# Decoder layer with attention, quantised context product and routed low-rank experts

A Trainium2 kernel in raw Bass, and a series of changes to it. Each change is traced through the code, then its result is given.

The kernel runs one decoder layer over 512 tokens in four tiles of 128, with one instruction block per engine and hand-placed semaphores. The sync engine streams weights into the four `raw` slots; ScalarE rounds them into `w_hi`, and VectorE or GPSIMD forms the remainder in `w_lo`, so TensorE can sum the hi and lo products into PSUM banks such as `p_flat` and `acc`. Self-attention over 32 heads is followed by a quantised product with the context and by a feed-forward step with a base matrix and routed low-rank experts. On VectorE, `later` hands out counts of the semaphore `chain`, `done` waits for a count, and `link` does both. The router keeps eight of fifteen softmax weights per token, folds them into `gate` and `hw`, and the results are added to `x_res` and stored.

## The inputs

The reference program's inputs, by name, type and shape:

~~~text
x: float32 [2, 256, 512]
ctx_4096: float32 [2, 512, 512]
L0_attn_Wq: float32 [512, 4096]
L0_attn_bq: float32 [4096]
L0_attn_Wk: float32 [512, 4096]
L0_attn_bk: float32 [4096]
L0_attn_Wv: float32 [512, 4096]
L0_attn_bv: float32 [4096]
L0_attn_Wo: float32 [4096, 512]
L0_attn_bo: float32 [512]
L0_attn_gq: float32 [4096]
L0_attn_gk: float32 [4096]
L0_xattn_x1_scale: float32 [1]
L0_xattn_x1_zp: float32 [1]
L0_xattn_x2_scale: float32 [1]
L0_xattn_x2_zp: float32 [1]
L0_ffn_base_W: float32 [512, 512]
L0_ffn_base_b: float32 [512]
L0_ffn_router_W: float32 [15, 512]
L0_ffn_router_b: float32 [15]
L0_ffn_A: float32 [8, 16, 512]
L0_ffn_B: float32 [8, 512, 16]
L0_ffn_expert_map: int32 [15]
~~~

## The kernel

This version passes the check below. Parts that the changes do not touch are left out, as marked.

~~~python
from contextlib import ExitStack
import concourse.bass as bass
from concourse import mybir
F32 = mybir.dt.float32
F32R = mybir.dt.float32r
BF16 = mybir.dt.bfloat16
I32 = mybir.dt.int32
ALU = mybir.AluOpType
ACT = mybir.ActivationFunctionType
AX = mybir.AxisListType
P = 128
B, S, D = 2, 256, 512
T = B * S
NT = T // P
NC = D // P
SKV = 512
NH, DH = 32, 128
NP = NH // 2
NS = 2 * NH
PW = 2 * DH
INNER = NH * DH
NE, RK, NR = 8, 16, 15
RA = P + NR + 1
EPS_LN, EPS_RMS = 1e-5, 1e-6
ROUND = 12582912.0
WARM_UP = 10
MID = 128.0
QMIN, QMAX = 0.0, 255.0
U1 = 2 * NH
def decoder_layer(nc, x, ctx_t, wk, wq, wv, wo, bk, bq, bv, bo, gk, gq, qscal, ra_w, base_b, router_b, bm_w,
                  expert_map, out):
    st = ExitStack()
    with st:
        def sem(name):
            return st.enter_context(nc.semaphore(name))
        def bank(name, shape, dt=F32):
            return st.enter_context(nc.psum_tensor(name, shape, dt))
        base = (nc.sbuf_base + 63) // 64 * 64
        top = [base]
        def place(name, shape, dt, at=None):
            size = {F32: 4, F32R: 4, BF16: 2, I32: 4}[dt]
            for n in shape[1:]:
                size *= n
            if at is None:
                at = top[0]
                top[0] += (size + 31) // 32 * 32
            return nc.alloc_sbuf_tensor_at(name, shape, dt, offset=at), at
        def here(name, shape, dt, at=None):
            return place(name, shape, dt, at)[0]
        xnt_hi = here("xnt_hi", [P, NC, T], F32R)
# ... lines 51 to 100 left out
        KS = T * 4
# ... lines 102 to 107 left out
        ctx_kept = nc.dram_tensor("ctx_kept", (P, B * NC, SKV), BF16, kind="Internal").ap()
# ... lines 109 to 234 left out
        x3_hi_done = sem("x3_hi_done")
        x3_lo_done = sem("x3_lo_done")
        low_rank_ready = sem("low_rank_ready")
        max_taken = sem("max_taken")
        router_exp_done = sem("router_exp_done")
        experts_marked = sem("experts_marked")
        hw_done = sem("hw_done")
        hwt_ready = sem("hwt_ready")
        hwt_hi_done = sem("hwt_hi_done")
        hwt_lo_done = sem("hwt_lo_done")
        y_ready = sem("y_ready")
        out_done = sem("out_done")
        def last_halves():
            return [p_flat[NT - 1][:, 0:PW], acc[1][:, 0:PW]]
        def out_parts():
            whole = [(t, slice(0, D), p_flat[t]) for t in range(NT - 1)]
            return whole + [(NT - 1, slice(g * PW, (g + 1) * PW), half) for g, half in enumerate(last_halves())]
        def peeled(n, first, end):
            return isinstance(n, int) and first <= n < end
        def head(a, h):
            return a[:, bass.ds(h, 1), :].rearrange("p a t -> p (a t)")
        def column(a, h):
            return a[:, bass.ds(h, 1)]
        def parts(n):
            return [w[:, n, 0:NC * DH].rearrange("p (c n) -> p c n", c=NC) for w in (w_hi, w_lo)]
        def pair_parts(n):
            return [w[:, n, :].rearrange("p (c n) -> p c n", c=NC) for w in (w_hi, w_lo)]
        block = st.enter_context(nc.Block())
        @block.sync
        def _(sp):
# ... lines 265 to 268 left out
            for dst, src in ((bk_c, bk), (bq_c, bq), (bv_c, bv), (g_c, gk), (gq_c, gq)):
                sp.dma_start(dst[:], src).then_inc(const_landed, 16)
            def load_heads(w, i, before):
                for r in range(4):
                    sp.wait_ge(w_lo_dve, before + 4 * i + r - 3)
                    sp.dma_start(raw[:, r, :], w[bass.ds(4 * i + r, 1)].rearrange("a p n -> (a p) n")
                                 ).then_inc(w_landed[r], 16)
# ... lines 276 to 289 left out
            def load_wv(pair, c, n):
                sp.dma_start(raw[:, n, :], wv[bass.ds(2 * pair + c, 1)].rearrange("a p n -> (a p) n")
                             ).then_inc(w_landed[n], 16)
            def load_wo(h):
                sp.dma_start(raw[:, 1, :], wo[bass.ds(h, 1)].rearrange("a p n -> (a p) n")
                             ).then_inc(w_landed[1], 16)
            for n in range(4):
                sp.wait_ge(w_lo_dve, U1 - 3 + n if n < 2 else U1 + n - 1)
                load_wv(n // 2, n % 2, n % 2)
            def pair_loads(p):
                for j in range(3 if peeled(p, NP - 1, NP) else 4):
                    if peeled(p, 0, 1) and j < 2:
                        sp.wait_ge(w_lo_dve, U1 + 3 + j)
                    else:
                        sp.wait_ge(w_lo_pool, 4 * p + j - 1)
                    if j % 2:
                        load_wo(2 * p + j // 2)
                    else:
                        load_wv(p + 2, j // 2, 0)
# ... lines 309 to 316 left out
            sp.dma_start(bm_f[:], bm_w).then_inc(bm_landed, 16)
            sp.dma_start(bb_b[:], base_b.partition_broadcast(P)).then_inc(base_b_landed, 16)
            sp.dma_start(rb_b[:], router_b.partition_broadcast(P)).then_inc(router_b_landed, 16)
            sp.dma_start(em_i[:], expert_map.partition_broadcast(P)).then_inc(map_landed, 16)
            pair_loads(11)
            sp.wait_ge(scores_ready, 2 * 22)
            sp.wait_ge(ctx_kept_out, 16)
            sp.dma_start(ctx_q[:], ctx_kept).then_inc(ctx_back, 16)
            for p in range(12, NP - 1):
                pair_loads(p)
            sp.dma_start(wo_last_f[:], wo[NH - 1]).then_inc(wo_last_landed, 16)
            pair_loads(NP - 1)
            for n, (t, cols, y) in enumerate(out_parts()):
                sp.wait_ge(out_done, n + 1)
                sp.dma_start(out[t][:, cols], xn[:, t, cols]).then_inc(stored, 16)
            sp.wait_ge(stored, 16 * (NT + 1))
        def column_sums(pe, b):
            if b == 0:
                pe.wait_ge(ctx_back, 16)
                pe.wait_ge(ones_b_made, 1)
            for c in range(NC):
                mm = pe.matmul(p_flat[1 + b], ones_b[:], ctx_q[:, b * NC + c, :], start=(c == 0), stop=(c == NC - 1))
            mm.then_inc(col_sums_ready, 1)
        def add_column_part(pe, t):
            pe.wait_ge(linear_done, t + 1)
            pe.matmul(acc[t][:], ident[:], corr[:, t // 2, :], start=False, stop=True, skip_group_check=True)
        def transpose_q1(pe, t):
            pe.wait_ge(q1_done, t + 1)
            if t >= 2:
                pe.wait_ge(scaled_done, t - 1)
            for c in range(NC):
                mm = pe.transpose(p_flat[2 + t % 2].bitcast(BF16)[:, c * P:(c + 1) * P],
                                  q1[:, t, c * P:(c + 1) * P], ident_b[:])
            mm.then_inc(q1t_ready, 1)
        def quant_product(pe, t):
            pe.wait_ge(q1t_out, t + 1)
            for c in range(NC):
                pe.matmul(p_flat[t % 2], q1t[:, t, c, :], ctx_q[:, t // 2 * NC + c, :], start=(c == 0),
                          stop=(c == NC - 1))
            for c in range(NC):
                mm = pe.matmul(p_flat[2 + t % 2][:, 511:512], q1t[:, t, c, :], ones_b[:, 0:1],
                               start=(c == 0), stop=(c == NC - 1))
            mm.then_inc(product_ready, 1)
        def transpose_x3(pe, t):
            pe.wait_ge(x3_normed, t + 1)
            for c in range(NC):
                mm = pe.transpose(acc[t][:, c * P:(c + 1) * P], xn[:, t, c * P:(c + 1) * P], ident[:])
            mm.then_inc(x3t_ready, 1)
        def low_rank(pe, t):
            pe.wait_ge(x3_lo_done, t + 1)
            if t == 0:
                pe.wait_ge(rab_lo_done, 1)
            hi = ra_hi[:].rearrange("p (c n) -> p c n", c=NC)
            lo = ra_lo[:].rearrange("p (c n) -> p c n", c=NC)
            tt = slice(t * P, (t + 1) * P)
            dst = acc[t][:, 0:RA]
            for c in range(NC):
                pe.matmul(dst, xnt_hi[:, c, tt], hi[:, c, :], start=(c == 0), stop=False)
                pe.matmul(dst, xnt_hi[:, c, tt], lo[:, c, :], start=False, stop=False)
                mm = pe.matmul(dst, xnt_lo[:, c, tt], hi[:, c, :], start=False, stop=(c == NC - 1))
            mm.then_inc(low_rank_ready, 1)
        def base_out(pe, t):
            tt = slice(t * P, (t + 1) * P)
            if t == 0:
                pe.wait_ge(w_lo_pool, NS - 1)
                pe.wait_ge(scaled_done, NT)
            if t < NT - 1:
                groups = [(p_flat[t].rearrange("p (g n) -> p g n", g=2), slice(0, 2))]
            else:
                groups = [(half, slice(g, g + 1)) for g, half in enumerate(last_halves())]
            for dst, g in groups:
                for c in range(NC):
                    hi, lo = [w[:, g, c * PW:(c + 1) * PW] for w in (w_hi, w_lo)]
                    pe.matmul(dst, xnt_hi[:, c, tt], hi, start=(c == 0), stop=False, skip_group_check=True)
                    pe.matmul(dst, xnt_hi[:, c, tt], lo, start=False, stop=False, skip_group_check=True)
                    pe.matmul(dst, xnt_lo[:, c, tt], hi, start=False, stop=False, skip_group_check=True)
        @block.tensor
        def _(pe):
            pe.wait_ge(consts_made, 1)
            for n in range(WARM_UP):
                pe.matmul(p_flat[0][:, 0:P], ident[:], ones[:], start=True, stop=True)
            for t in range(NT):
                pe.wait_ge(ln_done, t + 1)
                for c in range(NC):
                    mm = pe.transpose(acc[t][:, c * P:(c + 1) * P], xin[:, t, c * P:(c + 1) * P], ident[:])
                mm.then_inc(xt_ready, 1)
            def project(i, r, before):
                u = before + 4 * i + r
                n = r % 2
                pe.wait_ge(w_lo_dve, u + 1)
                if not peeled(u, 0, 2):
                    pe.wait_ge(squared, u - 1)
                hi, lo = parts(n)
                for c in range(NC):
                    pe.matmul(p_flat[2 + n], hi[:, c, :], xnt_hi[:, c, :], start=(c == 0), stop=False)
                    pe.matmul(p_flat[2 + n], lo[:, c, :], xnt_hi[:, c, :], start=False, stop=False)
                    if not peeled(u, 0, 1):
                        mm = pe.matmul(p_flat[2 + n], hi[:, c, :], xnt_lo[:, c, :], start=False,
                                       stop=(c == NC - 1))
                if peeled(u, 0, 1):
                    pe.wait_ge(xt_lo, NT)
                    for c in range(NC):
                        mm = pe.matmul(p_flat[2 + n], hi[:, c, :], xnt_lo[:, c, :], start=False,
                                       stop=(c == NC - 1))
                mm.then_inc(proj_ready, 1)
            def sum_squares(sums, dst, n):
                pe.wait_ge(summed, n)
                for t in range(NT):
                    mm = pe.matmul(dst[:, t:t + 1], sums[:, t * P:(t + 1) * P], ones[:, 0:1],
                                   start=True, stop=True)
                mm.then_inc(ssq_ready, 1)
            pe.wait_ge(xt_hi, NT)
            for r in range(4):
                project(0, r, 0)
            with pe.Fori(1, NH // 4 - 1) as i:
                for r in range(4):
                    project(i, r, 0)
            for r in range(4):
                pe.wait_ge(xb_lo_done, r + 1)
                for part in (xb_hi, xb_lo):
                    mm = pe.matmul(acc[r][:], ident_r[:], part[:, r, :], start=(part is xb_hi), stop=False,
                                   skip_group_check=True)
                mm.then_inc(xb_added, 1)
                project(NH // 4 - 1, r, 0)
            project(0, 0, NH)
            project(0, 1, NH)
            sum_squares(acc_k, p_flat[0], NH)
            project(0, 2, NH)
            project(0, 3, NH)
            pe.wait_ge(diag_made, NT)
            pe.matmul(p_flat[1], ones[:], diag[:].rearrange("p t n -> p (t n)"), start=True, stop=True
                      ).then_inc(rkb_ready, 1)
            with pe.Fori(1, NH // 4) as i:
                for r in range(4):
                    project(i, r, NH)
            def scores(h, b):
                s = 2 * h + b
                if b == 0:
                    pe.wait_ge(kq_lo, 2 * h + 2)
                if not peeled(s, 0, 1):
                    pe.wait_ge(exp_done, 2 * s)
                kb = slice(b * S, (b + 1) * S)
                for a in range(2):
                    qa = slice(b * S + a * P, b * S + (a + 1) * P)
                    pe.matmul(p_s[:, a, :], q_hi[:, qa], k_hi[:, kb], start=True, stop=False)
                    pe.matmul(p_s[:, a, :], q_lo[:, qa], k_hi[:, kb], start=False, stop=False)
                    mm = pe.matmul(p_s[:, a, :], q_hi[:, qa], k_lo[:, kb], start=False, stop=True)
                mm.then_inc(scores_ready, 1)
            def transpose_probs(s, b):
                pe.wait_ge(p_normed, s + 1)
                for m in range(2):
                    for a in range(2):
                        mm = pe.transpose(p_t[:, m, a * P:(a + 1) * P],
                                          probs[:, b, a, m * P:(m + 1) * P], ident[:])
                mm.then_inc(pt_ready, 1)
# ... lines 472 to 573 left out
            transpose_x3(pe, 3)
            low_rank(pe, 2)
            low_rank(pe, 3)
            base_out(pe, 1)
            base_out(pe, 2)
            pe.wait_ge(hw_done, 1)
            for t in range(NT):
                mm = pe.transpose(acc[0][:, t * P:(t + 1) * P], hw[:, t, :], ident[:])
            mm.then_inc(hwt_ready, 1)
            base_out(pe, 3)
            pe.wait_ge(rab_lo_done, 2)
            pe.wait_ge(hwt_lo_done, 1)
            for t, cols, y in out_parts():
                pe.matmul(y, hwt_hi[:, t, :], bm_hi[:, cols], start=False, stop=False, skip_group_check=True)
                pe.matmul(y, hwt_lo[:, t, :], bm_hi[:, cols], start=False, stop=False, skip_group_check=True)
                pe.matmul(y, hwt_hi[:, t, :], bm_lo[:, cols], start=False, stop=True, skip_group_check=True
                          ).then_inc(y_ready, 1)
        @block.scalar
        def _(act):
            def weights_hi(i, r, before, landed):
                u = before + 4 * i + r
                act.wait_ge(w_landed[r], 16 * (landed + i + 1))
                if not peeled(u, 0, 2):
                    act.wait_ge(proj_ready, u - 1)
                act.copy(w_hi[:, r % 2, 0:NC * DH], raw[:, r, :]).then_inc(w_hi_done, 1)
            def take(i, r, before, dst, bias):
                u = before + 4 * i + r
                act.wait_ge(proj_ready, u + 1)
# ... lines 602 to 641 left out
            def pair_weights_hi(n, buf, half_, landed):
                act.wait_ge(w_landed[n], 16 * (NH // 2 + landed))
                act.copy(w_hi[:, buf, half_ * 512:(half_ + 1) * 512], raw[:, n, :]).then_inc(w_hi_done, 1)
            def split_k_hi(h):
                act.copy(k_hi[:], head(k_all, h)).then_inc(kq_hi, 1)
            def split_q_hi(h):
                act.copy(q_hi[:], head(q_all, h)).then_inc(kq_hi, 1)
            def v_half_hi(pair, e, par):
                act.wait_ge(v_ready, 2 * pair + e + 1)
                act.copy(v_hi[:, par, 2 * e:2 * e + 2, :], p_v[:]).then_inc(v_hi_done, 1)
            def exps(h, b):
                s = 2 * h + b
                act.wait_ge(nb_done, s + 1)
                for a in range(2):
                    act.activation(probs[:, b, a, :], p_s[:, a, :], ACT.Exp, bias=nbias[:, b, a:a + 1],
                                   scale=rq_t[:, 2 * b + a:2 * b + a + 1], accum_out=rsum[:, b, a:a + 1]
                                   ).then_inc(exp_done, 1)
# ... lines 659 to 672 left out
            def column_part(b):
                act.wait_ge(col_sums_ready, b + 1)
                act.activation(corr[:, b, :], p_flat[1 + b], ACT.Identity, scale=qc[:, 3:4], bias=qc[:, 6:7]
                               ).then_inc(col_part_done, 1)
            def last_out_hi(b):
                act.wait_ge(pv_done, NS - 1 + b)
                cols = slice(b * S, (b + 1) * S)
                act.activation(o_last_hi[:, cols], (p_o[:] if b == 0 else p_flat[0])[:, cols], ACT.Identity,
                               bias=bv_c[:, NH - 1:NH]).then_inc(o_hi_done, 1)
# ... lines 682 to 726 left out
            act.wait_ge(bm_landed, 16)
            act.copy(bm_hi[:], bm_f[:]).then_inc(rab_hi_done, 1)
            last_out_hi(1)
            column_part(0)
            column_part(1)
            def linear(t):
                act.wait_ge(coef_ready, t // 2 + 1)
                act.activation(xn[:, t, :], acc[t][:], ACT.Identity, scale=cs[:, t:t + 1], bias=cb[:, t:t + 1]
                               ).then_inc(linear_done, 1)
            def q1_out(t):
                act.wait_ge(q1t_ready, t + 1)
                act.copy(q1t[:, t, :, :].rearrange("p c n -> p (c n)"), p_flat[2 + t % 2].bitcast(BF16)[:, 0:D]
                         ).then_inc(q1t_out, 1)
            def scaled(t):
                act.wait_ge(product_ready, t + 1)
                act.activation(rsd[:, t:t + 1], p_flat[2 + t % 2][:, 511:512], ACT.Copy, scale=qc[:, 5:6]
                               ).then_inc(row_part_done, 1)
                act.wait_ge(row_part_done, t + 1)
                act.activation(xn[:, t, :], p_flat[t % 2], ACT.Identity, scale=qc[:, 2:3], bias=rsd[:, t:t + 1]
                               ).then_inc(scaled_done, 1)
            def normalise(t):
                act.wait_ge(coef_ready, 3 + t)
                act.activation(xn[:, t, :], x_res[:, t, :], ACT.Identity, scale=rstd[:, t:t + 1],
                               bias=cb[:, t:t + 1]).then_inc(x3_normed, 1)
            def x3_hi(t):
                act.wait_ge(x3t_ready, t + 1)
                act.copy(xnt_hi[:, :, t * P:(t + 1) * P], acc[t][:].rearrange("p (c n) -> p c n", c=NC)
                         ).then_inc(x3_hi_done, 1)
# ... lines 755 to 773 left out
            x3_hi(3)
            act.wait_ge(max_taken, 1)
            act.activation(pr[:], logit[:], ACT.Exp).then_inc(router_exp_done, 1)
            act.wait_ge(hwt_ready, 1)
            act.copy(hwt_hi[:].rearrange("p t n -> p (t n)"), acc[0][:]).then_inc(hwt_hi_done, 1)
        @block.gpsimd
        def _(pool):
# ... lines 781 to 795 left out
            def add_square(i, r, before, sums):
                u = before + 4 * i + r
                pool.wait_ge(squared, u + 1)
                if not peeled(u, 0, 1):
                    pool.wait_ge(summed, u)
                pool.tensor_tensor(sums[:], sums[:], square[:, r % 2, :], ALU.add).then_inc(summed, 1)
            for r in range(4):
                add_square(0, r, 0, acc_k)
# ... lines 804 to 810 left out
            with pool.Fori(1, NH // 4) as i:
                for r in range(4):
                    add_square(i, r, NH, acc_q)
            def chunk_lo(dst, hi, slot, n):
                pool.wait_ge(w_hi_done, U1 + n + 1)
                pool.tensor_tensor(dst, raw[:, slot, :], hi, ALU.subtract).then_inc(w_lo_pool, 1)
            def pair_chunk_lo(buf, half_, slot, n):
                cols = slice(half_ * 512, (half_ + 1) * 512)
                chunk_lo(w_lo[:, buf, cols], w_hi[:, buf, cols], slot, n)
            def split_kq_lo(h):
                pool.wait_ge(kq_hi, 2 * h + 1)
                pool.tensor_tensor(k_lo[:], head(k_all, h), k_hi[:], ALU.subtract).then_inc(kq_lo, 1)
                pool.wait_ge(kq_hi, 2 * h + 2)
                pool.tensor_tensor(q_lo[:], head(q_all, h), q_hi[:], ALU.subtract).then_inc(kq_lo, 1)
            pool.wait_ge(ssq_out, 2)
            pool.tensor_tensor(rq_t[:], ssq[:], mhalf[:], ALU.pow).then_inc(rms_done, 1)
            def mark_experts():
                pool.wait_ge(map_landed, 16)
                pool.tensor_copy(emf[:], em_i[:]).then_inc(made, 1)
                pool.wait_ge(made, 6)
                for e in range(NE):
                    ins = pool.tensor_scalar(onehot[:, e, :], emf[:], float(e), None, ALU.is_equal)
                ins.then_inc(experts_marked, 1)
            def split_low_rank():
                pool.wait_ge(rab_hi_done, 1)
                pool.tensor_tensor(ra_lo[:], ra_f[:], ra_hi[:], ALU.subtract).then_inc(rab_lo_done, 1)
                pool.wait_ge(rab_hi_done, 2)
                pool.tensor_tensor(bm_lo[:], bm_f[:], bm_hi[:], ALU.subtract).then_inc(rab_lo_done, 1)
            def pair(p, par, last=False):
                for j in range(4):
                    h = 2 * p + j // 2
                    if j % 2 == 0 and not (last and j == 2):
                        split_kq_lo(h + 1)
                    if last and j == 3:
                        split_low_rank()
                        break
                    if last and j == 2:
                        pool.wait_ge(wo_last_hi_done, 1)
                        pool.tensor_tensor(wo_last_lo[:], wo_last_f[:], wo_last_hi[:], ALU.subtract
# ... lines 850 to 856 left out
            pair(0, 0)
            with pool.Fori(0, (NP - 6) // 2) as i:
                pair(2 * i + 1, 1)
                pair(2 * i + 2, 0)
            for p in range(NP - 5, NP - 1):
                pair(p, p % 2)
            pair(NP - 1, 1, last=True)
            for g in range(2):
                pool.wait_ge(var_ready, g + 1)
                pool.tensor_tensor(rstd[:, 2 * g:2 * g + 2], vare[:, 2 * g:2 * g + 2], mhalf[:, 0:2], ALU.pow
                                   ).then_inc(rstd_ready, 1)
            mark_experts()
            for t in range(NT):
                pool.wait_ge(var_ready, 3 + t)
                pool.tensor_tensor(rstd[:, t:t + 1], vare[:, t:t + 1], mhalf[:, 0:1], ALU.pow).then_inc(rstd_ready, 1)
            pool.wait_ge(base_b_landed, 16)
            pool.wait_ge(x3_normed, NT)
            for t in range(NT):
                pool.tensor_tensor(x_res[:, t, :], x_res[:, t, :], bb_b[:], ALU.add).then_inc(base_b_added, 1)
        @block.vector
        def _(dve):
            links = 0
            def link(ins):
                nonlocal links
                links += 1
                ins.then_inc(chain, 1)
                dve.wait_ge(chain, links)
            def later(ins):
                nonlocal links
                links += 1
                ins.then_inc(chain, 1)
                return links
            def done(n):
                dve.wait_ge(chain, n)
            def x_stats(t):
                dve.wait_ge(x_landed[t], 16)
                return later(dve.bn_stats(stats[:, t, :], xin[:, t, :]))
            def aggregate(t, n):
                done(n)
                return later(dve.bn_aggr(mv[:, t, :], stats[:, t, :]))
            def x_variance(t, n):
                done(n)
                dve.tensor_scalar(vare[:, t:t + 1], mv[:, t, 1:2], EPS_LN, None, ALU.add).then_inc(ln_var, 1)
            def normalise_x(t):
                dve.wait_ge(ln_rstd, t + 1)
                dve.tensor_scalar(xin[:, t, :], xin[:, t, :], mv[:, t, 0:1], rstd[:, t:t + 1],
                                  ALU.subtract, ALU.mult).then_inc(ln_done, 1)
            st0 = x_stats(0)
            st1 = x_stats(1)
# ... lines 906 to 918 left out
            normalise_x(3)
            def weights_lo(i, r, before):
                dve.wait_ge(w_hi_done, before + 4 * i + r + 1)
                n = r % 2
                dve.tensor_tensor(w_lo[:, n, 0:NC * DH], raw[:, r, :], w_hi[:, n, 0:NC * DH], ALU.subtract
                                  ).then_inc(w_lo_dve, 1)
            def norm_k(i, r):
                h = 4 * i + r
                dve.scalar_tensor_tensor(out=head(k_all, h), in0=head(k_all, h), scalar=column(g_c, h),
                                         in1=rkb[:], op0=ALU.mult, op1=ALU.mult).then_inc(k_normed, 1)
            weights_lo(0, 0, 0)
            for t in range(NT):
                dve.wait_ge(xt_hi, t + 1)
                tt = slice(t * P, (t + 1) * P)
                dve.tensor_tensor(xnt_lo[:, :, tt], acc[t][:].rearrange("p (c n) -> p c n", c=NC),
                                  xnt_hi[:, :, tt], ALU.subtract).then_inc(xt_lo, 1)
            for r in range(1, 4):
                weights_lo(0, r, 0)
# ... lines 937 to 950 left out
            def quantise_ctx(g, step):
                n = slice(2 * g, 2 * g + 2)
                c = ctx_f[:, n, :]
                if step == 0:
                    dve.wait_ge(ctx_landed[g], 16)
                    dve.tensor_scalar(c, c, qc[:, 1:2], qs_b[:, 3:4], ALU.mult, ALU.add).then_inc(ctx_step, 1)
                elif step == 1:
                    dve.wait_ge(ctx_step, 2 * g + 1)
                    dve.tensor_scalar(c, c, QMIN, QMAX, ALU.max, ALU.min).then_inc(ctx_step, 1)
                else:
                    dve.wait_ge(ctx_step, 2 * g + 2)
                    dve.tensor_scalar(ctx_k[:, n, :], c, ROUND, ROUND + MID, ALU.add, ALU.subtract
                                      ).then_inc(ctx_quantised, 1)
            def split_x(t, step):
                if step == 0:
                    dve.wait_ge(x_bo_landed, 16 * (NT + 1))
                    dve.tensor_tensor(xb[:, t, :], xb[:, t, :], bo_b[:], ALU.add).then_inc(xb_step, 1)
                elif step == 1:
                    dve.wait_ge(xb_step, 2 * t + 1)
                    dve.tensor_copy(xb_hi[:, t, :], xb[:, t, :]).then_inc(xb_step, 1)
                else:
                    dve.wait_ge(xb_step, 2 * t + 2)
                    dve.tensor_tensor(xb_lo[:, t, :], xb[:, t, :], xb_hi[:, t, :], ALU.subtract
                                      ).then_inc(xb_lo_done, 1)
# ... lines 975 to 980 left out
                            quant_constants()
                    elif n < 12:
                        quantise_ctx(n // 3, n % 3)
                    elif n < 24:
                        split_x(n // 3 - 4, n % 3)
            def mean_squares(src, n):
                dve.wait_ge(ssq_ready, n)
                dve.tensor_scalar(ssq[:], src[:, 0:NT], 1.0 / INNER, EPS_RMS, ALU.mult, ALU.add
                                  ).then_inc(ssq_out, 1)
            for r in range(3):
                weights_lo(0, r, NH)
            mean_squares(p_flat[0], 1)
            weights_lo(0, 3, NH)
            dve.wait_ge(rms_done, 1)
            for t in range(NT):
                dve.tensor_scalar(diag[:, t, :], ident[:], rk_t[:, t:t + 1], None, ALU.mult).then_inc(diag_made, 1)
            weights_lo(1, 0, NH)
            dve.wait_ge(rkb_ready, 1)
            link(dve.tensor_copy(rkb[:], p_flat[1]))
            normed = 0
            for u in range(5, NH):
                weights_lo(u // 4, u % 4, NH)
                for _ in range(2 if u % 5 == 3 else 1):
                    norm_k(normed // 4, normed % 4)
                    normed += 1
            assert normed == NH
            def slot_max(h, b):
                s = 2 * h + b
                dve.wait_ge(scores_ready, s + 1)
                dve.tensor_reduce(nmax[:, b, :], p_s[:], AX.X, ALU.max, negate=True).then_inc(max_done, 1)
                dve.wait_ge(max_done, s + 1)
                dve.tensor_tensor(nbias[:, b, :], nmax[:, b, :], rq_t[:, 2 * b:2 * b + 2], ALU.mult
                                  ).then_inc(nb_done, 1)
            def slot_norm(h, b):
                s = 2 * h + b
                dve.wait_ge(exp_done, 2 * s + 2)
                dve.reciprocal(rinv[:, b, :], rsum[:, b, :]).then_inc(rinv_done, 1)
                dve.wait_ge(rinv_done, s + 1)
                dve.tensor_scalar(probs[:, b, 0, :], probs[:, b, 0, :], rinv[:, b, 0:1], None, ALU.mult)
                dve.tensor_scalar(probs[:, b, 1, :], probs[:, b, 1, :], rinv[:, b, 1:2], None, ALU.mult
                                  ).then_inc(p_normed, 1)
            def v_half_lo(pair, e, par):
                dve.wait_ge(v_hi_done, 2 * pair + e + 1)
                dve.tensor_tensor(v_lo[:, par, 2 * e:2 * e + 2, :], p_v[:], v_hi[:, par, 2 * e:2 * e + 2, :],
                                  ALU.subtract).then_inc(v_lo_done, 1)
            def out_lo(h):
                dve.wait_ge(o_hi_done, h + 1)
                dve.scalar_tensor_tensor(out=o_lo[:], in0=p_o[:], scalar=column(bv_c, h), in1=o_hi[:],
                                         op0=ALU.add, op1=ALU.subtract).then_inc(o_lo_done, 1)
            def first_pairs_lo(n):
                dve.wait_ge(w_hi_done, U1 + n + 1)
                cols = slice(n % 2 * 512, n % 2 * 512 + 512)
                dve.tensor_tensor(w_lo[:, n // 2, cols], raw[:, n % 2, :], w_hi[:, n // 2, cols], ALU.subtract
                                  ).then_inc(w_lo_dve, 1)
            first_pairs_lo(0)
            first_pairs_lo(1)
            dve.wait_ge(kq_hi, 2)
            dve.tensor_tensor(k_lo[:], k_all[:, 0, :], k_hi[:], ALU.subtract).then_inc(kq_lo, 1)
            dve.tensor_tensor(q_lo[:], q_all[:, 0, :], q_hi[:], ALU.subtract).then_inc(kq_lo, 1)
            first_pairs_lo(2)
            v_half_lo(0, 0, 0)
# ... lines 1042 to 1047 left out
            def last_out_lo(b):
                dve.wait_ge(o_hi_done, NH + b)
                cols = slice(b * S, (b + 1) * S)
                dve.scalar_tensor_tensor(out=o_last_lo[:, cols], in0=(p_o[:] if b == 0 else p_flat[0])[:, cols],
                                         scalar=bv_c[:, NH - 1:NH], in1=o_last_hi[:, cols], op0=ALU.add,
                                         op1=ALU.subtract).then_inc(o_lo_done, 1)
            def pair(p, par, last=False):
                for j in range(4):
# ... lines 1056 to 1065 left out
                    dve.wait_ge(pt_hi_done, s + 1)
                    dve.tensor_tensor(pt_lo[:], p_t[:], pt_hi[:], ALU.subtract).then_inc(pt_lo_done, 1)
                    if not end:
                        slot_norm(h + b, 1 - b)
# ... lines 1070 to 1078 left out
            def pair_stats(g):
                for t in (2 * g, 2 * g + 1):
                    dve.wait_ge(x1_ready, t + 1)
                    n = later(dve.bn_stats(stats[:, t, :], acc[t][:]))
                return n
            def pair_variance(g, n):
                t0 = 2 * g
                done(n)
                later(dve.bn_aggr(mv[:, t0, :], stats[:, t0, :]))
                done(later(dve.bn_aggr(mv[:, t0 + 1, :], stats[:, t0 + 1, :])))
                dve.tensor_scalar(vare[:, t0:t0 + 2], mv[:, t0:t0 + 2, 1], EPS_LN, None, ALU.add
                                  ).then_inc(var_ready, 1)
            def pair_coefficients(g):
                a = slice(2 * g, 2 * g + 2)
                dve.wait_ge(rstd_ready, g + 1)
                link(dve.tensor_scalar(cs[:, a], rstd[:, a], qc[:, 0:1], None, ALU.mult))
                link(dve.tensor_tensor(cm[:, a], mv[:, a, 0], cs[:, a], ALU.mult))
                dve.tensor_scalar(cb[:, a], cm[:, a], -1.0, qs_b[:, 1:2], ALU.mult, ALU.add).then_inc(coef_ready, 1)
            def quantise(t0):
                n = [0, 0]
# ... lines 1099 to 1109 left out
            def second_sum(t):
                dve.wait_ge(scaled_done, t + 1)
                dve.tensor_tensor(x_res[:, t, :], acc[t][:], xn[:, t, :], ALU.add).then_inc(x2_done, 1)
            def stats3(t):
                dve.wait_ge(x2_done, t + 1)
                return later(dve.bn_stats(stats[:, t, :], x_res[:, t, :]))
            def variance3(t, n):
                done(n)
                link(dve.bn_aggr(mv[:, t, :], stats[:, t, :]))
                dve.tensor_scalar(vare[:, t:t + 1], mv[:, t, 1:2], EPS_LN, None, ALU.add).then_inc(var_ready, 1)
            def bias3(t):
                dve.wait_ge(rstd_ready, 3 + t)
                dve.scalar_tensor_tensor(out=cb[:, t:t + 1], in0=mv[:, t, 0:1], scalar=-1.0,
                                         in1=rstd[:, t:t + 1], op0=ALU.mult, op1=ALU.mult).then_inc(coef_ready, 1)
            def x3_lo(t):
                dve.wait_ge(x3_hi_done, t + 1)
                tt = slice(t * P, (t + 1) * P)
                dve.tensor_tensor(xnt_lo[:, :, tt], acc[t][:].rearrange("p (c n) -> p c n", c=NC),
                                  xnt_hi[:, :, tt], ALU.subtract).then_inc(x3_lo_done, 1)
            n = pair_stats(0)
            last_out_lo(1)
# ... lines 1131 to 1148 left out
            x3_lo(1)
            variance3(2, n2)
            second_sum(3)
            n3 = stats3(3)
            bias3(2)
            variance3(3, n3)
            bias3(3)
            x3_lo(2)
            x3_lo(3)
            dve.wait_ge(router_b_landed, 16)
            for t in range(NT):
                dve.wait_ge(low_rank_ready, t + 1)
                n = later(dve.tensor_tensor(logit[:, t, :], acc[t][:, P:P + NR], rb_b[:], ALU.add))
            done(n)
            def wide(a):
                return a.unsqueeze(2).to_broadcast([P, NT, NR])
            link(dve.tensor_reduce(fsm[:, 0:NT], logit[:], AX.X, ALU.max))
            dve.tensor_tensor(logit[:], logit[:], wide(fsm[:, 0:NT]), ALU.subtract).then_inc(max_taken, 1)
            dve.wait_ge(router_exp_done, 1)
            link(dve.tensor_reduce(fsm[:, NT:2 * NT], pr[:], AX.X, ALU.add))
            link(dve.reciprocal(fsm[:, 2 * NT:3 * NT], fsm[:, NT:2 * NT]))
            link(dve.tensor_tensor(pr[:], pr[:], wide(fsm[:, 2 * NT:3 * NT]), ALU.mult))
            for t in range(NT):
                n = later(dve.max(out=top8[:, t, :], in_=pr[:, t, :]))
            done(n)
            for t in range(NT):
                n = later(dve.match_replace(out=cut[:, t, :], in_to_replace=top8[:, t, :], in_values=pr[:, t, :],
                                            imm_value=-1.0))
            done(n)
            link(dve.scalar_tensor_tensor(out=kept[:], in0=cut[:], scalar=0.0, in1=pr[:],
                                          op0=ALU.is_lt, op1=ALU.mult))
            dve.wait_ge(experts_marked, 1)
            for t in range(NT):
                n = later(dve.tensor_tensor(spread[:, t, :, :], kept[:, t, :].unsqueeze(1).to_broadcast([P, NE, NR]),
                                            onehot[:], ALU.mult))
            done(n)
            link(dve.tensor_reduce(gate[:], spread[:], AX.X, ALU.add))
            for t in range(NT):
                ins = dve.scalar_tensor_tensor(out=hw[:, t, :].rearrange("p (e r) -> p e r", e=NE),
                                               in0=acc[t][:, 0:P].rearrange("p (e r) -> p e r", e=NE), scalar=2.0,
                                               in1=gate[:, t, :].unsqueeze(2).to_broadcast([P, NE, RK]),
                                               op0=ALU.mult, op1=ALU.mult)
            ins.then_inc(hw_done, 1)
            dve.wait_ge(hwt_hi_done, 1)
            dve.tensor_tensor(hwt_lo[:].rearrange("p t n -> p (t n)"), acc[0][:],
                              hwt_hi[:].rearrange("p t n -> p (t n)"), ALU.subtract).then_inc(hwt_lo_done, 1)
            for n, (t, cols, y) in enumerate(out_parts()):
                dve.wait_ge(base_b_added, t + 1)
                dve.wait_ge(y_ready, n + 1)
                dve.tensor_tensor(xn[:, t, cols], y, x_res[:, t, cols], ALU.add
                                  ).then_inc(out_done, 1)
def kernel(**inputs):
    import numpy as np
    from concourse import bacc
    from concourse.bass_utils import run_bass_kernel_spmd
    a = {k: np.asarray(v) for k, v in inputs.items()}
    def per_head(w):
        return np.ascontiguousarray(w.reshape(NC, P, NH, DH).transpose(2, 1, 0, 3)).reshape(NH, P, NC * DH)
    def per_pair(w):
        n = w.shape[1] // PW
        t = w.reshape(2, 2, P, n, PW).transpose(3, 0, 2, 1, 4)
        return np.ascontiguousarray(t).reshape(2 * n, P, 2 * PW)
    def columns(v):
        return np.ascontiguousarray(v.reshape(NH, DH).T)
    wv_base = np.concatenate([a["L0_attn_Wv"], a["L0_ffn_base_W"].T], axis=1)
    a_r = np.concatenate([a["L0_ffn_A"].reshape(NE * RK, D), a["L0_ffn_router_W"],
                          np.zeros((1, D), np.float32)], axis=0)
    arrays = {
        "in_x": a["x"].reshape(NT, P, D),
        "in_ctx": np.ascontiguousarray(a["ctx_4096"].reshape(B * NC, P, SKV).transpose(1, 0, 2)),
        "in_wk": per_head(a["L0_attn_Wk"]),
        "in_wq": per_head(a["L0_attn_Wq"]),
        "in_wv": per_pair(wv_base),
        "in_wo": a["L0_attn_Wo"].reshape(NH, DH, D),
        "in_bk": columns(a["L0_attn_bk"]),
        "in_bq": columns(a["L0_attn_bq"]),
        "in_bv": columns(a["L0_attn_bv"]),
        "in_bo": a["L0_attn_bo"],
        "in_gk": columns(a["L0_attn_gk"]),
        "in_gq": columns(a["L0_attn_gq"]),
        "in_qs": np.concatenate([a["L0_xattn_x1_scale"], a["L0_xattn_x1_zp"], a["L0_xattn_x2_scale"],
                                 a["L0_xattn_x2_zp"]]),
        "in_ra": np.ascontiguousarray(a_r.T.reshape(NC, P, RA).transpose(1, 0, 2)).reshape(P, NC * RA),
        "in_bb": a["L0_ffn_base_b"],
        "in_rb": a["L0_ffn_router_b"],
        "in_bm": np.ascontiguousarray(a["L0_ffn_B"].transpose(0, 2, 1)).reshape(NE * RK, D),
        "in_em": a["L0_ffn_expert_map"],
    }
    nc = bacc.Bacc("TRN2", target_bir_lowering=False, num_devices=1)
    args = [nc.dram_tensor(k, v.shape, mybir.dt.from_np(v.dtype), kind="ExternalInput").ap()
            for k, v in arrays.items()]
    y = nc.dram_tensor("out_y", (NT, P, D), F32, kind="ExternalOutput").ap()
    decoder_layer(nc, *args, y)
    r = run_bass_kernel_spmd(nc, [arrays], core_ids=[0])
    return r.results[0]["out_y"].reshape(B, S, D)
~~~

## The check

Each version is built for the chip and then run in the instruction-level simulator with its race detector on. The run must end, and the outputs must be finite and agree with the reference within bounds. A version can fail by a data race (a PSUM bank conflict among them), a semaphore race, a deadlock, NaN or inf, wrong values, a read of memory that it has not written, or a refusal by the build. The simulator fills memory that was never written with NaN and refuses most reads of bytes that still belong to an earlier tile.

## Change 1, to the kernel above

~~~diff
--- before.py
+++ after.py
@@ -27,6 +27,7 @@
 MID = 128.0
 QMIN, QMAX = 0.0, 255.0
 U1 = 2 * NH
+TAKEN = -3.0e38
 def decoder_layer(nc, x, ctx_t, wk, wq, wv, wo, bk, bq, bv, bo, gk, gq, qscal, ra_w, base_b, router_b, bm_w,
                   expert_map, out):
     st = ExitStack()
@@ -829,7 +830,7 @@
                 pool.tensor_copy(emf[:], em_i[:]).then_inc(made, 1)
                 pool.wait_ge(made, 6)
                 for e in range(NE):
-                    ins = pool.tensor_scalar(onehot[:, e, :], emf[:], float(e), None, ALU.is_equal)
+                    ins = pool.tensor_scalar(onehot[:, e, :], emf[:], float(e), 2.0, ALU.is_equal, ALU.mult)
                 ins.then_inc(experts_marked, 1)
             def split_low_rank():
                 pool.wait_ge(rab_hi_done, 1)
@@ -1158,34 +1159,28 @@
             dve.wait_ge(router_b_landed, 16)
             for t in range(NT):
                 dve.wait_ge(low_rank_ready, t + 1)
-                n = later(dve.tensor_tensor(logit[:, t, :], acc[t][:, P:P + NR], rb_b[:], ALU.add))
+                link(dve.tensor_tensor(logit[:, t, :], acc[t][:, P:P + NR], rb_b[:], ALU.add))
+                link(dve.max(out=top8[:, t, :], in_=logit[:, t, :]))
+                n = later(dve.match_replace(out=cut[:, t, :], in_to_replace=top8[:, t, :], in_values=logit[:, t, :],
+                                            imm_value=TAKEN))
             done(n)
-            def wide(a):
-                return a.unsqueeze(2).to_broadcast([P, NT, NR])
-            link(dve.tensor_reduce(fsm[:, 0:NT], logit[:], AX.X, ALU.max))
-            dve.tensor_tensor(logit[:], logit[:], wide(fsm[:, 0:NT]), ALU.subtract).then_inc(max_taken, 1)
+            dve.tensor_tensor(logit[:], logit[:], top8[:, :, 0:1].to_broadcast([P, NT, NR]), ALU.subtract
+                              ).then_inc(max_taken, 1)
             dve.wait_ge(router_exp_done, 1)
-            link(dve.tensor_reduce(fsm[:, NT:2 * NT], pr[:], AX.X, ALU.add))
-            link(dve.reciprocal(fsm[:, 2 * NT:3 * NT], fsm[:, NT:2 * NT]))
-            link(dve.tensor_tensor(pr[:], pr[:], wide(fsm[:, 2 * NT:3 * NT]), ALU.mult))
-            for t in range(NT):
-                n = later(dve.max(out=top8[:, t, :], in_=pr[:, t, :]))
-            done(n)
-            for t in range(NT):
-                n = later(dve.match_replace(out=cut[:, t, :], in_to_replace=top8[:, t, :], in_values=pr[:, t, :],
-                                            imm_value=-1.0))
-            done(n)
-            link(dve.scalar_tensor_tensor(out=kept[:], in0=cut[:], scalar=0.0, in1=pr[:],
+            link(dve.scalar_tensor_tensor(out=kept[:], in0=cut[:], scalar=TAKEN / 2, in1=pr[:],
                                           op0=ALU.is_lt, op1=ALU.mult))
+            total = later(dve.tensor_reduce(fsm[:, NT:2 * NT], pr[:], AX.X, ALU.add))
             dve.wait_ge(experts_marked, 1)
             for t in range(NT):
                 n = later(dve.tensor_tensor(spread[:, t, :, :], kept[:, t, :].unsqueeze(1).to_broadcast([P, NE, NR]),
                                             onehot[:], ALU.mult))
-            done(n)
+            done(total)
+            later(dve.reciprocal(fsm[:, 2 * NT:3 * NT], fsm[:, NT:2 * NT]))
             link(dve.tensor_reduce(gate[:], spread[:], AX.X, ALU.add))
             for t in range(NT):
                 ins = dve.scalar_tensor_tensor(out=hw[:, t, :].rearrange("p (e r) -> p e r", e=NE),
-                                               in0=acc[t][:, 0:P].rearrange("p (e r) -> p e r", e=NE), scalar=2.0,
+                                               in0=acc[t][:, 0:P].rearrange("p (e r) -> p e r", e=NE),
+                                               scalar=fsm[:, 2 * NT + t:2 * NT + t + 1],
                                                in1=gate[:, t, :].unsqueeze(2).to_broadcast([P, NE, RK]),
                                                op0=ALU.mult, op1=ALU.mult)
             ins.then_inc(hw_done, 1)
~~~

The change picks the top eight router entries from raw logits, moves the softmax division into the scalar operand that forms `hw`, doubles `onehot`, and places one `done(total)` after the `spread` products. Two things are to be checked: whether every write of `spread` has completed before the `tensor_reduce` into `gate` reads it, and whether `cut` marks exactly the eight largest logits of each token.

`later` adds one to `links` and returns the count, and `done(k)` waits until `chain` holds k. Call the count of the `tensor_reduce` into `fsm` k, so `total` is k. The four `spread` products take k+1 to k+4, and `done(total)` behind them asks for k only. The reciprocal takes k+5. The `tensor_reduce` that reads `spread[:]` takes k+6, and the wait inside its `link` comes after it. None of the four writes of `spread` is covered by a wait when `gate` is formed.

The Trainium skill's VectorE page says that program order on this engine does not make a read after a write safe, and that a semaphore or one intervening op removed the stale reads it measured. The reciprocal is such an op, so that staleness might not show on a chip, but the race detector asks for a wait.

For `cut`, each add and each `dve.max` is linked, `match_replace` puts `TAKEN` over the eight values of `top8`, and `kept` tests below -1.5e38. The marks are right; the read of `spread` is a data race.

Verdict: it fails with a data race.

Result: the version failed with a data race.

~~~text
RaceCondition: Single-core race (core 0)
READ(spread_124) without proper synchronization with prior op WRITE(spread_124) which is DVE instruction #675, but this READ is only synchronized with DVE instructions through #674.
Prior Instruction I-4541 : DVE TensorTensor wait:S[experts_marked]>=1 out=[dt.float32@spread_124_set:[[480, 128], [1, 120]]] in=[dt.float32@kept_123_set:[[60, 128], [0, 8], [1, 15]], dt.float32@onehot_118_set:[[120, 128], [1, 120]]] op=AluOpType.mult  update:S[chain]++1
Current Instruction I-4547 : DVE TensorReduce out=[dt.float32@gate_125_set:[[32, 128], [1, 32]]] in=[dt.float32@spread_124_set:[[480, 128], [15, 32], [1, 15]]] op=AluOpType.add axis=AxisListType.X  update:S[chain]++1
~~~

## Change 2, to the kernel above

~~~diff
--- before.py
+++ after.py
@@ -27,6 +27,7 @@
 MID = 128.0
 QMIN, QMAX = 0.0, 255.0
 U1 = 2 * NH
+TAKEN = -3.0e38
 def decoder_layer(nc, x, ctx_t, wk, wq, wv, wo, bk, bq, bv, bo, gk, gq, qscal, ra_w, base_b, router_b, bm_w,
                   expert_map, out):
     st = ExitStack()
@@ -829,7 +830,7 @@
                 pool.tensor_copy(emf[:], em_i[:]).then_inc(made, 1)
                 pool.wait_ge(made, 6)
                 for e in range(NE):
-                    ins = pool.tensor_scalar(onehot[:, e, :], emf[:], float(e), None, ALU.is_equal)
+                    ins = pool.tensor_scalar(onehot[:, e, :], emf[:], float(e), 2.0, ALU.is_equal, ALU.mult)
                 ins.then_inc(experts_marked, 1)
             def split_low_rank():
                 pool.wait_ge(rab_hi_done, 1)
@@ -1182,10 +1183,12 @@
                 n = later(dve.tensor_tensor(spread[:, t, :, :], kept[:, t, :].unsqueeze(1).to_broadcast([P, NE, NR]),
                                             onehot[:], ALU.mult))
             done(n)
+            later(dve.reciprocal(fsm[:, 2 * NT:3 * NT], fsm[:, NT:2 * NT]))
             link(dve.tensor_reduce(gate[:], spread[:], AX.X, ALU.add))
             for t in range(NT):
                 ins = dve.scalar_tensor_tensor(out=hw[:, t, :].rearrange("p (e r) -> p e r", e=NE),
-                                               in0=acc[t][:, 0:P].rearrange("p (e r) -> p e r", e=NE), scalar=2.0,
+                                               in0=acc[t][:, 0:P].rearrange("p (e r) -> p e r", e=NE),
+                                               scalar=fsm[:, 2 * NT + t:2 * NT + t + 1],
                                                in1=gate[:, t, :].unsqueeze(2).to_broadcast([P, NE, RK]),
                                                op0=ALU.mult, op1=ALU.mult)
             ins.then_inc(hw_done, 1)
~~~

The change doubles `onehot`, takes the reciprocal of the sums in `fsm` again after the `spread` products, and uses it in place of 2.0 as the scalar that forms `hw`. Two things are to be checked: whether each gate weight in `hw` is divided by its softmax sum exactly once, and whether the reciprocal's write to `fsm` completes before the `hw` instructions read it.

The lines ahead of the selection still stand: `tensor_reduce` puts the sum S of each token's exponentials into `fsm[:, NT:2 * NT]`, `reciprocal` gives 1/S, and `pr` is multiplied by `wide(fsm[:, 2 * NT:3 * NT])`. `kept` therefore holds probabilities that are already divided by S. The doubled `onehot` makes `gate` twice their sum per expert, which takes over the old scalar 2.0. The added `reciprocal` reads the same sums, and `fsm[:, 2 * NT + t:2 * NT + t + 1]` multiplies 1/S in once more.

So `hw` carries 2e/S² where 2e/S is meant. The maximum is subtracted before `ACT.Exp`, so one of fifteen positive terms is 1 and S lies above 1 and at most at 15. Each token's low-rank part shrinks by its own S.

The order is sound: the reciprocal takes chain count k, the `tensor_reduce` into `gate` takes k+1, and its `link` waits for k+1 before the first `hw` instruction. The scalar arrives complete but is one division too many, and the outputs come out wrong.

Verdict: it gives wrong values.

Result: the version gave wrong values.

~~~text
output 0 (2, 256, 512): relative error 3.741e-02 (under 2e-2 is asked for); farthest at (0, 233, 15): 21.296796798706055 for 26.275053024291992
~~~

## Change 3, to the kernel above

~~~diff
--- before.py
+++ after.py
@@ -27,6 +27,7 @@
 MID = 128.0
 QMIN, QMAX = 0.0, 255.0
 U1 = 2 * NH
+TAKEN = -3.0e38
 def decoder_layer(nc, x, ctx_t, wk, wq, wv, wo, bk, bq, bv, bo, gk, gq, qscal, ra_w, base_b, router_b, bm_w,
                   expert_map, out):
     st = ExitStack()
@@ -829,7 +830,7 @@
                 pool.tensor_copy(emf[:], em_i[:]).then_inc(made, 1)
                 pool.wait_ge(made, 6)
                 for e in range(NE):
-                    ins = pool.tensor_scalar(onehot[:, e, :], emf[:], float(e), None, ALU.is_equal)
+                    ins = pool.tensor_scalar(onehot[:, e, :], emf[:], float(e), 2.0, ALU.is_equal, ALU.mult)
                 ins.then_inc(experts_marked, 1)
             def split_low_rank():
                 pool.wait_ge(rab_hi_done, 1)
@@ -1158,34 +1159,28 @@
             dve.wait_ge(router_b_landed, 16)
             for t in range(NT):
                 dve.wait_ge(low_rank_ready, t + 1)
-                n = later(dve.tensor_tensor(logit[:, t, :], acc[t][:, P:P + NR], rb_b[:], ALU.add))
+                link(dve.tensor_tensor(logit[:, t, :], acc[t][:, P:P + NR], rb_b[:], ALU.add))
+                link(dve.max(out=top8[:, t, :], in_=logit[:, t, :]))
+                n = later(dve.match_replace(out=cut[:, t, :], in_to_replace=top8[:, t, :], in_values=logit[:, t, :],
+                                            imm_value=TAKEN))
             done(n)
-            def wide(a):
-                return a.unsqueeze(2).to_broadcast([P, NT, NR])
-            link(dve.tensor_reduce(fsm[:, 0:NT], logit[:], AX.X, ALU.max))
-            dve.tensor_tensor(logit[:], logit[:], wide(fsm[:, 0:NT]), ALU.subtract).then_inc(max_taken, 1)
+            dve.tensor_tensor(logit[:], logit[:], top8[:, :, 0:1].to_broadcast([P, NT, NR]), ALU.subtract
+                              ).then_inc(max_taken, 1)
             dve.wait_ge(router_exp_done, 1)
-            link(dve.tensor_reduce(fsm[:, NT:2 * NT], pr[:], AX.X, ALU.add))
-            link(dve.reciprocal(fsm[:, 2 * NT:3 * NT], fsm[:, NT:2 * NT]))
-            link(dve.tensor_tensor(pr[:], pr[:], wide(fsm[:, 2 * NT:3 * NT]), ALU.mult))
-            for t in range(NT):
-                n = later(dve.max(out=top8[:, t, :], in_=pr[:, t, :]))
-            done(n)
-            for t in range(NT):
-                n = later(dve.match_replace(out=cut[:, t, :], in_to_replace=top8[:, t, :], in_values=pr[:, t, :],
-                                            imm_value=-1.0))
-            done(n)
-            link(dve.scalar_tensor_tensor(out=kept[:], in0=cut[:], scalar=0.0, in1=pr[:],
+            link(dve.scalar_tensor_tensor(out=kept[:], in0=cut[:], scalar=TAKEN / 2, in1=pr[:],
                                           op0=ALU.is_lt, op1=ALU.mult))
+            total = later(dve.tensor_reduce(fsm[:, NT:2 * NT], pr[:], AX.X, ALU.add))
             dve.wait_ge(experts_marked, 1)
             for t in range(NT):
                 n = later(dve.tensor_tensor(spread[:, t, :, :], kept[:, t, :].unsqueeze(1).to_broadcast([P, NE, NR]),
                                             onehot[:], ALU.mult))
             done(n)
+            later(dve.reciprocal(fsm[:, 2 * NT:3 * NT], fsm[:, NT:2 * NT]))
             link(dve.tensor_reduce(gate[:], spread[:], AX.X, ALU.add))
             for t in range(NT):
                 ins = dve.scalar_tensor_tensor(out=hw[:, t, :].rearrange("p (e r) -> p e r", e=NE),
-                                               in0=acc[t][:, 0:P].rearrange("p (e r) -> p e r", e=NE), scalar=2.0,
+                                               in0=acc[t][:, 0:P].rearrange("p (e r) -> p e r", e=NE),
+                                               scalar=fsm[:, 2 * NT + t:2 * NT + t + 1],
                                                in1=gate[:, t, :].unsqueeze(2).to_broadcast([P, NE, RK]),
                                                op0=ALU.mult, op1=ALU.mult)
             ins.then_inc(hw_done, 1)
~~~

The change picks the top eight router entries from raw logits, applies the softmax reciprocal as the scalar that forms `hw`, doubles `onehot`, and keeps `done(n)` after the `spread` products. Two things are to be checked: whether `done(n)` and the following `link` cover both `spread` and `fsm` before they are read, and whether selection by `TAKEN` in `cut` matches selection on probabilities.

The `tensor_reduce` into `fsm` takes a chain count k, and the four `spread` products take k+1 to k+4, so n is k+4. Only n increments of `chain` have been handed out when `done(n)` waits, so it passes when every one of them has arrived: the sums in `fsm` and all four parts of `spread` are written. The reciprocal takes n+1, the `tensor_reduce` into `gate` n+2, and its `link` waits for n+2. Both operands of `hw`, the scalar from `fsm` and `gate`, are complete.

Exponentiating and dividing by a positive sum keep the order of a token's fifteen logits, so the eight largest logits are the eight largest probabilities. `match_replace` writes -3.0e38 over them in `cut`, and `kept` tests below -1.5e38, which ordinary logits do not reach. `done(n)` of the first loop holds the in-place subtraction until every `cut` is made.

`kept` then holds undivided exponentials. `onehot` brings 2.0 and the scalar brings 1/S, each once, which is the weight of the kernel above.

Verdict: it passes the check.

Result: the version passed the check.

## Change 4, to the kernel above

This one passes the check and is taken as given; some later changes start from it.

~~~diff
--- before.py
+++ after.py
@@ -244,11 +244,6 @@
         hwt_lo_done = sem("hwt_lo_done")
         y_ready = sem("y_ready")
         out_done = sem("out_done")
-        def last_halves():
-            return [p_flat[NT - 1][:, 0:PW], acc[1][:, 0:PW]]
-        def out_parts():
-            whole = [(t, slice(0, D), p_flat[t]) for t in range(NT - 1)]
-            return whole + [(NT - 1, slice(g * PW, (g + 1) * PW), half) for g, half in enumerate(last_halves())]
         def peeled(n, first, end):
             return isinstance(n, int) and first <= n < end
         def head(a, h):
@@ -326,10 +321,10 @@
                 pair_loads(p)
             sp.dma_start(wo_last_f[:], wo[NH - 1]).then_inc(wo_last_landed, 16)
             pair_loads(NP - 1)
-            for n, (t, cols, y) in enumerate(out_parts()):
-                sp.wait_ge(out_done, n + 1)
-                sp.dma_start(out[t][:, cols], xn[:, t, cols]).then_inc(stored, 16)
-            sp.wait_ge(stored, 16 * (NT + 1))
+            for t in range(NT):
+                sp.wait_ge(out_done, t + 1)
+                sp.dma_start(out[t], xn[:, t, :]).then_inc(stored, 16)
+            sp.wait_ge(stored, 16 * NT)
         def column_sums(pe, b):
             if b == 0:
                 pe.wait_ge(ctx_back, 16)
@@ -380,16 +375,14 @@
             if t == 0:
                 pe.wait_ge(w_lo_pool, NS - 1)
                 pe.wait_ge(scaled_done, NT)
-            if t < NT - 1:
-                groups = [(p_flat[t].rearrange("p (g n) -> p g n", g=2), slice(0, 2))]
-            else:
-                groups = [(half, slice(g, g + 1)) for g, half in enumerate(last_halves())]
-            for dst, g in groups:
+            for g in range(2):
+                hi, lo = pair_parts(g)
+                dst = p_flat[t][:, g * PW:(g + 1) * PW]
                 for c in range(NC):
-                    hi, lo = [w[:, g, c * PW:(c + 1) * PW] for w in (w_hi, w_lo)]
-                    pe.matmul(dst, xnt_hi[:, c, tt], hi, start=(c == 0), stop=False, skip_group_check=True)
-                    pe.matmul(dst, xnt_hi[:, c, tt], lo, start=False, stop=False, skip_group_check=True)
-                    pe.matmul(dst, xnt_lo[:, c, tt], hi, start=False, stop=False, skip_group_check=True)
+                    pe.matmul(dst, xnt_hi[:, c, tt], hi[:, c, :], start=(g == 0 and c == 0), stop=False,
+                              skip_group_check=True)
+                    pe.matmul(dst, xnt_hi[:, c, tt], lo[:, c, :], start=False, stop=False, skip_group_check=True)
+                    pe.matmul(dst, xnt_lo[:, c, tt], hi[:, c, :], start=False, stop=False, skip_group_check=True)
         @block.tensor
         def _(pe):
             pe.wait_ge(consts_made, 1)
@@ -442,10 +435,10 @@
             project(0, 1, NH)
             sum_squares(acc_k, p_flat[0], NH)
             project(0, 2, NH)
-            project(0, 3, NH)
             pe.wait_ge(diag_made, NT)
             pe.matmul(p_flat[1], ones[:], diag[:].rearrange("p t n -> p (t n)"), start=True, stop=True
                       ).then_inc(rkb_ready, 1)
+            project(0, 3, NH)
             with pe.Fori(1, NH // 4) as i:
                 for r in range(4):
                     project(i, r, NH)
@@ -583,10 +576,11 @@
             base_out(pe, 3)
             pe.wait_ge(rab_lo_done, 2)
             pe.wait_ge(hwt_lo_done, 1)
-            for t, cols, y in out_parts():
-                pe.matmul(y, hwt_hi[:, t, :], bm_hi[:, cols], start=False, stop=False, skip_group_check=True)
-                pe.matmul(y, hwt_lo[:, t, :], bm_hi[:, cols], start=False, stop=False, skip_group_check=True)
-                pe.matmul(y, hwt_hi[:, t, :], bm_lo[:, cols], start=False, stop=True, skip_group_check=True
+            for t in range(NT):
+                y = p_flat[t]
+                pe.matmul(y, hwt_hi[:, t, :], bm_hi[:], start=False, stop=False, skip_group_check=True)
+                pe.matmul(y, hwt_lo[:, t, :], bm_hi[:], start=False, stop=False, skip_group_check=True)
+                pe.matmul(y, hwt_hi[:, t, :], bm_lo[:], start=False, stop=True, skip_group_check=True
                           ).then_inc(y_ready, 1)
         @block.scalar
         def _(act):
@@ -990,20 +984,20 @@
             for r in range(3):
                 weights_lo(0, r, NH)
             mean_squares(p_flat[0], 1)
+            dve.wait_ge(rms_done, 1)
+            for t in range(NT):
+                dve.tensor_scalar(diag[:, t, :], ident[:], rk_t[:, t:t + 1], None, ALU.mult).then_inc(diag_made, 1)
             weights_lo(0, 3, NH)
-            dve.wait_ge(rms_done, 1)
-            for t in range(NT):
-                dve.tensor_scalar(diag[:, t, :], ident[:], rk_t[:, t:t + 1], None, ALU.mult).then_inc(diag_made, 1)
-            weights_lo(1, 0, NH)
             dve.wait_ge(rkb_ready, 1)
             link(dve.tensor_copy(rkb[:], p_flat[1]))
-            normed = 0
-            for u in range(5, NH):
-                weights_lo(u // 4, u % 4, NH)
-                for _ in range(2 if u % 5 == 3 else 1):
-                    norm_k(normed // 4, normed % 4)
-                    normed += 1
-            assert normed == NH
+            for r in range(4):
+                weights_lo(1, r, NH)
+                norm_k(0, r)
+                norm_k(1, r)
+            with dve.Fori(2, NH // 4) as i:
+                for r in range(4):
+                    weights_lo(i, r, NH)
+                    norm_k(i, r)
             def slot_max(h, b):
                 s = 2 * h + b
                 dve.wait_ge(scores_ready, s + 1)
@@ -1192,11 +1186,10 @@
             dve.wait_ge(hwt_hi_done, 1)
             dve.tensor_tensor(hwt_lo[:].rearrange("p t n -> p (t n)"), acc[0][:],
                               hwt_hi[:].rearrange("p t n -> p (t n)"), ALU.subtract).then_inc(hwt_lo_done, 1)
-            for n, (t, cols, y) in enumerate(out_parts()):
+            for t in range(NT):
                 dve.wait_ge(base_b_added, t + 1)
-                dve.wait_ge(y_ready, n + 1)
-                dve.tensor_tensor(xn[:, t, cols], y, x_res[:, t, cols], ALU.add
-                                  ).then_inc(out_done, 1)
+                dve.wait_ge(y_ready, t + 1)
+                dve.tensor_tensor(xn[:, t, :], p_flat[t], x_res[:, t, :], ALU.add).then_inc(out_done, 1)
 def kernel(**inputs):
     import numpy as np
     from concourse import bacc
~~~

## Change 5, on top of change 4

~~~diff
--- before.py
+++ after.py
@@ -864,8 +864,8 @@
                 pool.wait_ge(var_ready, 3 + t)
                 pool.tensor_tensor(rstd[:, t:t + 1], vare[:, t:t + 1], mhalf[:, 0:1], ALU.pow).then_inc(rstd_ready, 1)
             pool.wait_ge(base_b_landed, 16)
-            pool.wait_ge(x3_normed, NT)
-            for t in range(NT):
+            for t in range(NT):
+                pool.wait_ge(x3_normed, t + 1)
                 pool.tensor_tensor(x_res[:, t, :], x_res[:, t, :], bb_b[:], ALU.add).then_inc(base_b_added, 1)
         @block.vector
         def _(dve):
@@ -984,6 +984,7 @@
             for r in range(3):
                 weights_lo(0, r, NH)
             mean_squares(p_flat[0], 1)
+            weights_lo(0, 3, NH)
             dve.wait_ge(rms_done, 1)
             for t in range(NT):
                 dve.tensor_scalar(diag[:, t, :], ident[:], rk_t[:, t:t + 1], None, ALU.mult).then_inc(diag_made, 1)
~~~

The change makes the `bb_b` addition wait on `x3_normed` tile by tile and inserts a `weights_lo(0, 3, NH)` call before the wait on `rms_done`. Two things are to be checked: whether each value of `w_lo_dve` corresponds to exactly one finished weight unit for its waiters, and whether `x3_normed` at `t + 1` implies that all earlier readers of `x_res[:, t, :]` are finished.

`weights_lo(0, 3, NH)` is unit 32 + 3 = 35. The version it starts from calls it once, after the `diag` products; that call stays, and a second now stands before the wait on `rms_done`. Units 0 to 34 bring `w_lo_dve` to 35, the first call makes it 36 and the repeat 37.

In `load_heads` with `before` at NH, i = 1 and r = 3, the sync engine waits for 32 + 4 + 3 - 3 = 36 and then loads unit 39 into `raw[:, 3, :]`. The first call releases that DMA. The repeat reads `raw[:, 3, :]` again, and its only wait, `w_hi_done` at 36, rests on the older load. Nothing orders this read against the new write, so `raw` is raced. Count 37 would also release `project` for unit 36 before its `w_lo` exists, but that count comes only after the repeat has read.

On gpsimd, `var_ready` at 6 covers all four `stats3` reads of `x_res`, and `normalise(t)` raises `x3_normed` on completing its own read. That place holds.

Verdict: it fails with a data race.

Result: the version failed with a data race.

~~~text
RaceCondition: Single-core race (core 0)
READ(raw_65) without proper synchronization with prior op WRITE(raw_65) that updates w_landed3 to 160, but this READ only waited on w_landed3 >= 144. The prior op is SDMA packets on HWDGE queue of SP (qSPDynamicHW) engines 0,1,2,3,4,5,6,7,8,9,10,11,12,13,14,15 (#59 on engine 0).
Prior Instruction I-270 :  SP DMACopy out=[dt.float32@raw_65_set+1536:[[2048, 128], [1, 512]], R64[SP_bcreg0_lo:SP_bcreg0_hi]] in=[dt.float32@in_wq_set:R[SP_tmp_268][[512, 128], [1, 512]], R64[SP_bcreg0_lo:SP_bcreg0_hi]] queue=qSPDynamicHW mode=Copy oob_is_err=True cce_op=AluOpType.bypass single_packet=False ant_dge_precooked=True  update:S[w_landed3]+=16
[cut]
~~~

## Change 6, on top of change 4

~~~diff
--- before.py
+++ after.py
@@ -864,8 +864,8 @@
                 pool.wait_ge(var_ready, 3 + t)
                 pool.tensor_tensor(rstd[:, t:t + 1], vare[:, t:t + 1], mhalf[:, 0:1], ALU.pow).then_inc(rstd_ready, 1)
             pool.wait_ge(base_b_landed, 16)
-            pool.wait_ge(x3_normed, NT)
-            for t in range(NT):
+            for t in range(NT):
+                pool.wait_ge(x3_normed, t + 1)
                 pool.tensor_tensor(x_res[:, t, :], x_res[:, t, :], bb_b[:], ALU.add).then_inc(base_b_added, 1)
         @block.vector
         def _(dve):
~~~

The change moves the gpsimd wait on `x3_normed` into the loop, so that each tile's `bb_b` addition waits for `t + 1` and not for `NT`. Two things are to be checked: whether every reader of the old `x_res[:, t, :]` has finished once `x3_normed` reaches `t + 1`, and whether `base_b_added` at `t + 1` implies that tile `t` holds its sum.

The printed readers of the old `x_res[:, t, :]` are `stats3(t)` on VectorE and `normalise(t)` on ScalarE. Before this loop gpsimd has waited for `var_ready` up to 3 + 3 = 6: two increments come from `pair_variance` and four from `variance3`. `variance3(t, n)` runs `done(n)` on the count of its `bn_stats`, so all four statistics reads are finished by then. `normalise(t)` carries the increment of `x3_normed` on the instruction that reads the tile, so the count t + 1 arrives when that read has completed. `transpose_x3` uses the same count for tile t. Tiles above t may still be read, but they are other columns of `x_res`.

The four additions carry one increment of `base_b_added` each, in the order of t. The Trainium skill's GPSIMD page says that each core takes its share of the instructions in order and that an instruction completes when all eight cores are done, so addition t completes no earlier than addition t - 1. The count t + 1 means that tiles 0 to t hold their sums, and VectorE's last loop waits for exactly that count.

Verdict: it passes the check.

Result: the version passed the check.

## Change 7, on top of change 3

~~~diff
--- before.py
+++ after.py
@@ -830,7 +830,7 @@
                 pool.tensor_copy(emf[:], em_i[:]).then_inc(made, 1)
                 pool.wait_ge(made, 6)
                 for e in range(NE):
-                    ins = pool.tensor_scalar(onehot[:, e, :], emf[:], float(e), 2.0, ALU.is_equal, ALU.mult)
+                    ins = pool.tensor_scalar(onehot[:, e, :], emf[:], float(e), None, ALU.is_equal)
                 ins.then_inc(experts_marked, 1)
             def split_low_rank():
                 pool.wait_ge(rab_hi_done, 1)
@@ -1169,7 +1169,7 @@
             dve.wait_ge(router_exp_done, 1)
             link(dve.scalar_tensor_tensor(out=kept[:], in0=cut[:], scalar=TAKEN / 2, in1=pr[:],
                                           op0=ALU.is_lt, op1=ALU.mult))
-            total = later(dve.tensor_reduce(fsm[:, NT:2 * NT], pr[:], AX.X, ALU.add))
+            later(dve.tensor_reduce(fsm[:, NT:2 * NT], pr[:], AX.X, ALU.add))
             dve.wait_ge(experts_marked, 1)
             for t in range(NT):
                 n = later(dve.tensor_tensor(spread[:, t, :, :], kept[:, t, :].unsqueeze(1).to_broadcast([P, NE, NR]),
~~~

The change makes `onehot` a plain equality result without the multiplication by 2.0, and no longer stores the chain count of the `tensor_reduce` into `fsm`. Two things are to be checked: whether the factor 2.0 enters `hw` exactly once along `onehot`, `gate` and `fsm`, and whether the sums in `fsm` are complete before the reciprocal reads them.

In the version it starts from, `onehot` is `(emf == e) * 2.0`, and the scalar that forms `hw` is `fsm[:, 2 * NT + t:2 * NT + t + 1]`, the reciprocal 1/S of the token's sum. The constant `scalar=2.0` of the kernel above has gone from that instruction. Now `onehot` is 1.0 or 0.0, `spread` is `kept` times that, and `gate` is the plain sum of undivided exponentials e per expert. `hw` becomes `acc` times 1/S times `gate`, which is e/S. The factor 2.0 enters nowhere on this path: not by `onehot`, not by `gate`, not by `fsm`.

The sums are in order. `later` still adds one to `links` and to `chain` for the `tensor_reduce` into `fsm`, at count k. The four `spread` products take k+1 to k+4, and `done(n)` waits for k+4, which needs the increment at k, before the reciprocal reads `fsm[:, NT:2 * NT]`.

`hwt_hi` and `hwt_lo` carry the halved `hw` into the `bm` products, so every token receives half of its low-rank part and the outputs are wrong.

Verdict: it gives wrong values.

Result: the version gave wrong values.

~~~text
output 0 (2, 256, 512): relative error 4.053e-02 (under 2e-2 is asked for); farthest at (0, 196, 309): 0.22601938247680664 for 4.388144493103027
~~~
